# A change to a kernel

A Trainium2 kernel in raw Bass. Each change is traced through the code before it is run; then its result is given, and at the end why.

## The inputs

From the reference program:

~~~python
kernel_name = 'mk_seq_postln_d1_jaxref_r4_0c1eed'
~~~

The reference program's inputs, by name, type and shape:

~~~text
L0_attn_x: float32 [2, 2048, 256]
L0_attn_Wd: float32 [256, 256]
L0_attn_bd: float32 [256]
L0_attn_Wi: float32 [256, 256]
L0_attn_bi: float32 [256]
L0_attn_gamma: float32 [256]
L0_attn_beta: float32 [256]
L0_ffn_Wg: float32 [8, 256]
L0_ffn_routing_bias: float32 [8]
L0_ffn_W1: float32 [8, 682, 256]
L0_ffn_W2: float32 [8, 682, 256]
L0_ffn_W3: float32 [8, 256, 682]
L0_ffn_Ws1: float32 [682, 256]
L0_ffn_Ws2: float32 [682, 256]
L0_ffn_Ws3: float32 [256, 682]
~~~

## The kernel

This version passes the check below. Parts that the changes do not touch are left out, as marked.

~~~python
from contextlib import ExitStack
import numpy as np
import concourse.bass as bass
from concourse import mybir
P = 128
ALU = mybir.AluOpType
ACT = mybir.ActivationFunctionType
F32 = mybir.dt.float32
F16 = mybir.dt.float16
U32 = mybir.dt.uint32
AX_X = mybir.AxisListType.X
I32 = mybir.dt.int32
LN_EPS = 1e-5
TT = 512
JT = TT // P
TB = 256
JB = TB // P
XS = 16.0
WS = 64.0
def dims(H, D):
    full = H // P
    rem = H - full * P
    return full, rem, D // P
class Tally:
    def __init__(self, eng, sem, per_turn=0, turn=0):
        self.eng, self.sem, self.base, self.n = eng, sem, turn * per_turn, 0
    def add(self, ins):
        self.n += 1
        return ins.then_inc(self.sem, 1)
    def wait(self):
        self.eng.wait_ge(self.sem, self.base + self.n)
def build(nc, xT, x_tok, small, wpack, out):
    E1 = wpack.shape[0]
    E = E1 - 1
    K = 4
    N, D = x_tok.shape
    B = 2
    H = 682
    FC, REM, KD = dims(H, D)
    NC = FC + 1
    NT = N // P
    NSTEP = N // TT
    AHEAD = 2
    EARLY = NSTEP - AHEAD
    NS = N // TB
    S1 = 9
    S2 = NS - S1
    NR = K * N // TB + E
    MW = KD * (2 * FC + 1) * P
    DW = NC * D
    HVS = 4
    SLOTS = 3
    GS = 4
    FIELD_BITS = 7
    FIELD = 1 << FIELD_BITS
    R2 = 64
    BIG = 32768.0
    OG, OB, OR, OC, OGW = 0, D, 2 * D, 2 * D + E, 2 * D + E + 4
    OW = OGW + KD * E
    SM = OW + 2 * KD * D
    NG = K * N // P + E
    assert small.shape[1] == SM and KD == 2 and B == 2 and JB == 2 and NG * P < BIG
    assert HVS == 4 and NC == 6
    assert NT < FIELD and NR < FIELD and (NG + 1) * FIELD ** 2 < 1 << 24
    OWN = [[], [0, 1], [2], [3], [4], [], [5, 6]]
    EXTRA = [0, 2, 2, 3, 2, 0, 0]
    assert OWN[-1]
    assert len(EXTRA) == S2 and sum(EXTRA) == S1 and sorted(sum(OWN, [])) == list(range(S2))
    eo = nc.dram_tensor("rows_by_place", [NG * P, D], F32, kind="Internal").ap()
    xs = eo.bitcast(F16)
    ctx = ExitStack()
    with ctx:
        def sb(name, shape, dt):
            return ctx.enter_context(nc.sbuf_tensor(name, shape, dt))
        def sem(name):
            return ctx.enter_context(nc.semaphore(name))
        sm = sb("sm", [P, SM], F32)
        ident = sb("ident", [P, P], F32)
        tri = sb("tri", [P, P], F16)
        ones = sb("ones", [P, P], F16)
        zeros = sb("zeros", [P, D], F32)
        y = sb("y", [P, NT, D], F32)
        y_hl = sb("y_hl", [P, NT, 2, D], F16)
        work = sb("work", [P, 15, KD * TT], F32)
        def kt(n):
            return work[:, n, :].rearrange("p (k t) -> p k t", k=KD)
        def jd(n):
            return work[:, n, :].rearrange("p (j d) -> p j d", j=JT)
        xt, dec, inj, st, u, zr, yb = ([v(2 * n + b) for b in range(B)]
                                       for n, v in enumerate((kt, kt, kt, kt, jd, jd, jd)))
        yT = kt(14)
        hot = work[:, 10, :]
        hot2 = work[:, 11, :]
        SETW = (MW + DW) // (KD * TT) + 1
        assert 2 * SETW <= 10
        ident_h = sb("ident_h", [P, P], F16)
        neg_half = sb("neg_half", [P, JT], F32)
        carry = sb("carry", [P, B, KD], F32)
        stat = sb("stat", [P, 8, 6], F32)
        mv1 = [sb(f"mv1{b}", [P, JT, 2], F32) for b in range(B)]
        mv2 = [sb(f"mv2{b}", [P, JT, 2], F32) for b in range(B)]
        ve = sb("ve", [P, JT], F32)
        rs1 = [sb(f"rs1{b}", [P, JT], F32) for b in range(B)]
        rs2 = [sb(f"rs2{b}", [P, JT], F32) for b in range(B)]
        gate = sb("gate", [P, NT, E], F32)
        top = sb("top", [P, NT, 8], F32)
        topi = sb("topi", [P, NT, 8], U32)
        topf = sb("topf", [P, NT, K], F32)
        ex = sb("ex", [P, NT, E], F32)
        es = sb("es", [P, NT], F32)
        iota_e = sb("iota_e", [P, E], F32)
        iota_r = sb("iota_r", [P, 1], F32)
        mask = sb("mask", [P, NT, E], F32)
        mask_h = sb("mask_h", [P, NT, E], F16)
        seg = sb("seg", [P, E, NT], F32)
        tot = sb("tot", [P, E, NT], F32)
        inc = sb("inc", [P, E, NT], F32)
        key = sb("key", [P, NT, E], F32)
        wk = sb("wk", [P, NT, K], F32)
        place = sb("place", [P, K, NT], U32)
        one8 = sb("one8", [P, E], F32)
        cnt = sb("cnt", [P, 8, E], F32)
        cnt_i = sb("cnt_i", [P, 3, E], I32)
        pair_n = sb("pair_n", [P, E // 2], F32)
        blocks = sb("blocks", [P, E], I32)
        pairs = sb("pairs", [P, E // 2], I32)
        pad = sb("pad", [P, E], F32)
        pad2 = sb("pad2", [P, E], F32)
        pad_at = sb("pad_at", [P, E], U32)
        stage = sb("stage", [P, MW + DW], F32)
        wshared = sb("wshared", [P, 2 * (MW + DW)], F16)
        def weight_set(flat):
            return (flat[:, 0:2 * MW].rearrange("p (s n) -> p s n", s=2),
                    flat[:, 2 * MW:2 * (MW + DW)].rearrange("p (s n) -> p s n", s=2))
        wa, w3 = zip(*[weight_set(f) for f in
                       [work[:, w * SETW:(w + 1) * SETW, :].rearrange("p n f -> p (n f)").bitcast(F16)
                        for w in range(2)] + [wshared]])
        SH = 2
        rows = sb("rows", [P, JB, 2 * D], F16)
        xb = sb("xb", [P, 2, KD, TB], F16)
        sil = sb("sil", [P, SLOTS, TB], F32)
        g32 = sb("g32", [P, SLOTS, TB], F32)
        g_hi = sb("g_hi", [P, NC, TB], F16)
        g_lo = sb("g_lo", [P, FC, TB], F16)
        eb = sb("eb", [P, JB, D], F32)
        back = sb("back", [P, GS, D], F32)
        low_room = back
        assert GS == JT
        nmv = sb("nmv", [P, 8, 2], F32)
        nv = sb("nv", [P, 8], F32)
        nr = sb("nr", [P, 8], F32)
        na = sb("na", [P, 8], F32)
        nb = sb("nb", [P, 8], F32)
        psA = ctx.enter_context(nc.psum_tensor("psA", [P, 4, 512], F32))
        psB = ctx.enter_context(nc.psum_tensor("psB", [P, 2, 512], F32))
        psC = ctx.enter_context(nc.psum_tensor("psC", [P, 2, 512], F32))
        PO = 0
        small_loaded = sem("small_loaded")
        wdi_loaded = sem("wdi_loaded")
        passed = sem("passed")
        xT_loaded = [sem(f"xT_loaded{b}") for b in range(B)]
        x_loaded = [sem(f"x_loaded{b}") for b in range(B)]
        weights_loaded = sem("weights_loaded")
        bases_written = sem("bases_written")
        consts_ready = sem("consts_ready")
        pool_steps = sem("pool_steps")
        convert_steps = sem("convert_steps")
        scale_steps = sem("scale_steps")
        products_ready = sem("products_ready")
        products_read = sem("products_read")
        table_loaded = sem("table_loaded")
        dve_steps = sem("dve_steps")
        states_ready = sem("states_ready")
        states_turned = sem("states_turned")
        states_read = sem("states_read")
        moments1_ready = sem("moments1_ready")
        moments2_ready = sem("moments2_ready")
        rstd1_ready = sem("rstd1_ready")
        rstd2_ready = sem("rstd2_ready")
        residual_ready = sem("residual_ready")
        first_normed = sem("first_normed")
        y_ready = sem("y_ready")
        y_copied = sem("y_copied")
        y_high_ready = sem("y_high_ready")
        y_low_ready = sem("y_low_ready")
        y_scaled = sem("y_scaled")
        x_doubled = sem("x_doubled")
        yT_ready = sem("yT_ready")
        yT_turned = sem("yT_turned")
        logits_summed = sem("logits_summed")
        logits_ready = sem("logits_ready")
        shifted_ready = sem("shifted_ready")
        exps_ready = sem("exps_ready")
        route_steps = sem("route_steps")
        mask_ready = sem("mask_ready")
        ranks_ready = sem("ranks_ready")
        blocks_ready = sem("blocks_ready")
        places_ready = sem("places_ready")
        pad_places_ready = sem("pad_places_ready")
        row_weights_ready = sem("row_weights_ready")
        scattered = [sem(f"scattered{k}") for k in range(K)]
        pads_written = [sem(f"pads_written{n}") for n in range(2)]
        weight_set_ready = sem("weight_set_ready")
        up_weights_ready = sem("up_weights_ready")
        rows_loaded = sem("rows_loaded")
        spare_filled = sem("spare_filled")
        rows_turned = sem("rows_turned")
        xb_ready = sem("xb_ready")
        up_ready = sem("up_ready")
        silu_ready = sem("silu_ready")
        gated_ready = sem("gated_ready")
        gated_high_ready = sem("gated_high_ready")
        gated_low_ready = sem("gated_low_ready")
        down_ready = sem("down_ready")
        down_read = sem("down_read")
        rows_stored = sem("rows_stored")
        rows_gathered = [sem(f"rows_gathered{q}") for q in range(GS)]
        rows_added = sem("rows_added")
        lot_ready = sem("lot_ready")
        norm_steps = sem("norm_steps")
        groups_normed = sem("groups_normed")
        out_stored = sem("out_stored")
        block = ctx.enter_context(nc.Block())
        gamma = sm[:, OG:OG + D]
        beta = sm[:, OB:OB + D]
        rb = sm[:, OR:OR + E]
        bd = sm[:, OC:OC + 2]
        bi = sm[:, OC + 2:OC + 4]
        wg = sm[:, OGW:OGW + KD * E]
        wdi = sm[:, OW:OW + 2 * KD * D].rearrange("p (w k e) -> p w k e", w=2, k=KD)
        NCONST = 13
        steps = range(NSTEP)
        def tok(s):
            return (s % B) * (N // B) + s // B * TT
        def counted(eng, sem_, value):
            eng.wait_ge(sem_, value)
            eng.sem_inc(passed, 1)
        def one(ap, t):
            return ap[:, bass.ds(t, 1), :].rearrange("p a d -> p (a d)")
        moves_rows = (nc.sync, nc.scalar)
        def expert_row(eng, e):
            word = eng.value_load(blocks[0:1, bass.ds(e, 1)], min_val=1, max_val=(NG + 1) * FIELD ** 2 - 1)
            groups = eng.snap(word & (FIELD - 1), min_val=1, max_val=NT)
            first = eng.snap((word >> FIELD_BITS) & (FIELD - 1), min_val=0, max_val=NR)
            group = eng.snap(word >> (2 * FIELD_BITS), min_val=0, max_val=NG) if eng in moves_rows else None
            return eng.snap(groups >> 1), eng.snap(groups & 1), first, group
        def pair_rows(eng, p):
            if eng in moves_rows:
                return [expert_row(eng, 2 * p + w) for w in range(2)]
            word = eng.value_load(pairs[0:1, bass.ds(p, 1)], min_val=1, max_val=(NT + 1) * FIELD ** 2 - 1)
            first = eng.snap(word & (FIELD - 1), min_val=0, max_val=NR)
            n = [eng.snap((word >> FIELD_BITS) & (FIELD - 1), min_val=1, max_val=NT),
                 eng.snap(word >> (2 * FIELD_BITS), min_val=1, max_val=NT)]
            return [(eng.snap(n[0] >> 1), eng.snap(n[0] & 1), first, None),
                    (eng.snap(n[1] >> 1), eng.snap(n[1] & 1), eng.snap(first + ((n[0] + 1) >> 1)), None)]
        def expert_blocks(eng, row, run):
            full, half, first, group = row
            with eng.If(full > 0):
                with eng.Fori(0, full) as i:
                    run(TB, first + i, None if group is None else group + JB * i)
            with eng.If(half > 0):
                run(P, eng.snap(first + full), None if group is None else eng.snap(group + JB * full))
        def blocks_until(eng, e):
            full, half, first, _ = expert_row(eng, e)
            return eng.snap(eng.snap(first + full) + half)
        FINISH = [[S1 + q for q in OWN[i]] + list(range(sum(EXTRA[:i]), sum(EXTRA[:i + 1]))) for i in range(S2)]
        LOTS = [i for i in range(S2) if FINISH[i]]
        ORDER = []
        for i in range(S2):
            ORDER += [q for q in dict.fromkeys([S1 + i] + FINISH[i]) if q not in ORDER]
        assert sorted(ORDER) == list(range(NS))
        def experts(eng, run, first=None):
            with eng.Fori(0, E // 2) as p:
                pair = pair_rows(eng, p)
                for w in range(2):
                    if first:
                        first(2 * p + w)
                    expert_blocks(eng, pair[w], lambda T, b, group: run(w, T, b, group))
        @block.sync
        def _(sp):
            sp.dma_start(sm[:, OW:SM], small[:, OW:SM]).then_inc(wdi_loaded, 16)
            spare = K * N
            def fill_spare():
                sp.wait_ge(consts_ready, NCONST)
                sp.dma_start(eo[spare:NG * P, :].rearrange("(n p) d -> p n d", p=P),
                             zeros[:, :].unsqueeze(1).to_broadcast([P, NG - spare // P, D])).then_inc(spare_filled, 16)
            def load_shared(b, i):
                if not isinstance(b, int) or b > 0:
                    sp.wait_ge(rows_turned, b)
                sp.dma_start(rows[:, :, :], y_hl[:, bass.ds(JB * i, JB), :, :].rearrange("p j s d -> p j (s d)"))\
                    .then_inc(rows_loaded, 16)
            def load_turned(s):
                if s >= B:
                    sp.wait_ge(products_ready, 4 * (s - B) + 4)
                sp.dma_start(xt[s % B], xT[:, :, tok(s):tok(s) + TT]).then_inc(xT_loaded[s % B], 16)
            def load_residual(s):
                if s >= B:
                    sp.wait_ge(first_normed, s - B + 1)
                sp.dma_start(u[s % B], x_tok[tok(s):tok(s) + TT, :].rearrange("(j p) d -> p j d", p=P))\
                    .then_inc(x_loaded[s % B], 16)
            load_turned(0)
            sp.dma_start(sm[:, 0:OW], small[:, 0:OW]).then_inc(small_loaded, 16)
            load_turned(1)
            load_residual(0)
            load_residual(1)
            load_turned(2)
            for s in steps:
                if B <= s + 1 < NSTEP:
                    load_residual(s + 1)
                if s + AHEAD + 1 < NSTEP:
                    load_turned(s + AHEAD + 1)
                if s == 1:
                    fill_spare()
                if s == EARLY:
                    load_shared(0, 0)
            sp.wait_ge(y_low_ready, NSTEP)
            for i in range(1, S1):
                load_shared(i, i)
            sp.wait_ge(blocks_ready, 1)
            def load_rows(T, b, group):
                sp.wait_ge(rows_turned, S1 + b)
                r0 = nc.s_assert_within(sp.snap(group * P), 0, (NG - T // P) * P)
                sp.dma_start(rows[:, 0:T // P, :], xs[bass.ds(r0, T), :].rearrange("(j p) d -> p j d", p=P))\
                    .then_inc(rows_loaded, 16)
            for e in range(E):
                if e < K:
                    sp.wait_ge(scattered[e], 16 * NT)
                if e < 2:
                    sp.wait_ge(pads_written[e], 16 * (E - 1 if e else 1))
                expert_blocks(sp, expert_row(sp, e), load_rows)
            r = blocks_until(sp, E - 1)
            with sp.Fori(S1, NS) as i:
                load_shared(r + i, i)
        @block.gpsimd
        def _(pool):
            pool.memset(ident[:, :], 0.0).then_inc(bases_written, 1)
            pool.memset(tri[:, :], 1.0).then_inc(bases_written, 1)
            pool.memset(ident_h[:, :], 0.0).then_inc(bases_written, 1)
            pool.memset(seg[:, :, :], 1.0).then_inc(bases_written, 1)
            pool.wait_ge(bases_written, 4)
            pool.affine_select(out=ident[:, :], in_=ident[:, :], compare_op=ALU.not_equal, fill=1.0, base=0,
                               pattern=[[-1, P]], channel_multiplier=1).then_inc(consts_ready, 1)
            pool.affine_select(out=ident_h[:, :], in_=ident_h[:, :], compare_op=ALU.not_equal, fill=1.0, base=0,
                               pattern=[[-1, P]], channel_multiplier=1).then_inc(consts_ready, 1)
            pool.affine_select(out=tri[:, :], in_=tri[:, :], compare_op=ALU.is_gt, fill=0.0, base=0,
                               pattern=[[1, P]], channel_multiplier=-1).then_inc(consts_ready, 1)
            pool.memset(seg[:, :, 0:1], 0.0).then_inc(consts_ready, 1)
            pool.memset(ones[:, :], 1.0).then_inc(consts_ready, 1)
            pool.memset(one8[:, :], 1.0).then_inc(consts_ready, 1)
            pool.memset(zeros[:, :], 0.0).then_inc(consts_ready, 1)
            pool.memset(neg_half[:, :], -0.5).then_inc(consts_ready, 1)
            pool.memset(carry[:, :, :], 0.0).then_inc(consts_ready, 1)
            pool.memset(g_hi[:, :, :], 0.0).then_inc(consts_ready, 1)
            pool.memset(w3[SH][:, 1, FC * D:DW], 0.0).then_inc(consts_ready, 1)
            pool.iota(iota_e[:, :], pattern=[[1, E]], base=0, channel_multiplier=0,
                      allow_small_or_imprecise_dtypes=True).then_inc(consts_ready, 1)
            pool.iota(iota_r[:, :], pattern=[[P, 1]], base=0, channel_multiplier=1,
                      allow_small_or_imprecise_dtypes=True).then_inc(consts_ready, 1)
            pool.sem_inc(down_read, 1)
            pool.sem_inc(gated_ready, HVS)
            pool.sem_inc(gated_low_ready, SLOTS)
            pool.sem_inc(rows_stored, 16)
            pool.wait_ge(small_loaded, 16)
            pool.wait_ge(consts_ready, NCONST)
            t = Tally(pool, pool_steps)
            def rstd(mv, rs, mv_sem, s, rs_sem):
                pool.wait_ge(mv_sem, s + 1)
                t.add(pool.tensor_scalar(ve[:, :], mv[:, :, 1], 1.0, LN_EPS, ALU.mult, ALU.add))
                t.wait()
                t.add(pool.tensor_tensor(rs[:, :], ve[:, :], neg_half[:, :], ALU.pow))
                t.wait()
                pool.sem_inc(rs_sem, 1)
            def residual(s):
                b = s % B
                pool.wait_ge(x_doubled, s + 1)
                pool.tensor_tensor(u[b], u[b], beta.unsqueeze(1).to_broadcast([P, JT, D]), ALU.add)\
                    .then_inc(residual_ready, 1)
            def low_rows(s):
                b = s % B
                g0 = tok(s) // P
                pool.wait_ge(y_high_ready, s + 1)
                pool.wait_ge(y_scaled, s + 1)
                pool.tensor_tensor(y_hl[:, g0:g0 + JT, 1, :], low_room[:, :, :], y_hl[:, g0:g0 + JT, 0, :],
                                   ALU.subtract).then_inc(y_low_ready, 1)
            MP = MW // 4
            pieces = [(a * MP, MP) for a in range(4)] + [(MW, DW // 2), (MW + DW // 2, DW // 2)]
            def fetch(n):
                pool.dma_start(stage[:, :], wpack[n]).then_inc(weights_loaded, 16)
            def parts_of(w, a, m):
                return [(wa[w][:, i, a:a + m] if a < MW else w3[w][:, i, a - MW:a - MW + m]) for i in range(2)]
            def high_part(t, w, a, m):
                t.add(pool.tensor_scalar(parts_of(w, a, m)[0], stage[:, a:a + m], WS, 1.0, ALU.mult, ALU.mult))
                t.add(pool.tensor_scalar(stage[:, a:a + m], stage[:, a:a + m], WS, 1.0, ALU.mult, ALU.mult))
            def low_part(t, w, a, m):
                hi, lo = parts_of(w, a, m)
                full = m if a + m < MW + DW else m - D
                t.add(pool.tensor_tensor(lo[:, 0:full], stage[:, a:a + full], hi[:, 0:full], ALU.subtract))
                if full < m:
                    t.wait()
                    t.add(pool.tensor_tensor(lo[0:R2, full:m], stage[0:R2, a + full:a + m], hi[0:R2, full:m],
                                             ALU.subtract))
            residual(0)
            fetch(0)
            for s in steps:
                b = s % B
                rstd(mv1[b], rs1[b], moments1_ready, s, rstd1_ready)
                if s + 1 < NSTEP:
                    residual(s + 1)
                if 1 <= s <= len(pieces):
                    if s == 1:
                        pool.wait_ge(weights_loaded, 16)
                    high_part(t, SH, *pieces[s - 1])
                rstd(mv2[b], rs2[b], moments2_ready, s, rstd2_ready)
                if s:
                    low_rows(s - 1)
                if 1 <= s <= len(pieces):
                    low_part(t, SH, *pieces[s - 1])
                    if s == 4:
                        t.wait()
                        pool.sem_inc(up_weights_ready, 1)
                    if s == len(pieces):
                        t.wait()
                        pool.sem_inc(weight_set_ready, 1)
                        fetch(1)
            low_rows(NSTEP - 1)
            def convert(n, w):
                pool.wait_ge(weights_loaded, 16 * n + 16)
                t = Tally(pool, convert_steps, 3 * len(pieces) + 1, n - 1)
                for a, m in pieces:
                    high_part(t, w, a, m)
                t.wait()
                for a, m in pieces:
                    low_part(t, w, a, m)
                t.wait()
                pool.sem_inc(weight_set_ready, 1)
            pool.wait_ge(products_ready, 4 * NSTEP)
            pool.wait_ge(states_turned, 2 * NSTEP)
            pool.wait_ge(first_normed, NSTEP)
            pool.wait_ge(y_low_ready, NSTEP)
            for w in range(2):
                last = pool.memset(w3[w][:, 1, FC * D:DW], 0.0)
            last.then_inc(consts_ready, 1)
            pool.wait_ge(consts_ready, NCONST + 1)
            convert(1, 0)
            fetch(2)
            pool.wait_ge(places_ready, 1)
            pool.wait_ge(spare_filled, 16)
            for k in range(K):
                for n in range(NT):
                    pool.indirect_dma_start(
                        out=xs, out_offset=bass.IndirectOffsetOnAxis(ap=place[:, k, n:n + 1], axis=0),
                        in_=y_hl[:, n, :, :].rearrange("p s d -> p (s d)"), in_offset=None).then_inc(scattered[k], 16)
                if k < 2:
                    if k == 0:
                        pool.wait_ge(pad_places_ready, 1)
                    for e in ([0], range(1, E))[k]:
                        pool.indirect_dma_start(
                            out=xs, out_offset=bass.IndirectOffsetOnAxis(ap=pad_at[:, e:e + 1], axis=0),
                            in_=zeros[:, :].bitcast(F16), in_offset=None, bounds_check=NG * P - 1, oob_is_err=False)\
                            .then_inc(pads_written[k], 16)
                if k == 1:
                    convert(2, 1)
                    fetch(3)
            pool.wait_ge(blocks_ready, 1)
            t3 = Tally(pool, scale_steps)
            turn = [0]
            def gather(k, n):
                q = turn[0] % GS
                if turn[0] >= GS:
                    pool.wait_ge(rows_added, turn[0] - GS + 1)
                pool.indirect_dma_start(
                    out=back[:, q, :], out_offset=None, in_=eo,
                    in_offset=bass.IndirectOffsetOnAxis(ap=place[:, k, n:n + 1], axis=0)).then_inc(rows_gathered[q], 16)
                turn[0] += 1
            def add_rows(k, n, m):
                q = m % GS
                pool.wait_ge(rows_gathered[q], 16 * (m // GS + 1))
                t3.add(pool.tensor_scalar(back[:, q, :], back[:, q, :], wk[:, n, k:k + 1], 1.0, ALU.mult, ALU.mult))
                t3.wait()
                pool.tensor_tensor(y[:, n, :], y[:, n, :], back[:, q, :], ALU.add).then_inc(rows_added, 1)
            def combine(k):
                order = list(range(NT)) if k < K - 1 else [n for q in ORDER for n in range(q * JB, (q + 1) * JB)]
                for a, n in enumerate(order):
                    gather(k, n)
                    if a >= GS - 1:
                        add_rows(k, order[a - GS + 1], turn[0] - GS)
                for a in range(NT - GS + 1, NT):
                    add_rows(k, order[a], turn[0] - NT + a)
            pool.wait_ge(row_weights_ready, 1)
            for e in range(E):
                done = blocks_until(pool, e)
                if e + 2 < E:
                    counted(pool, down_ready, done + S1)
                    convert(e + 3, e % 2)
                    if e + 4 <= E:
                        fetch(e + 4)
                if e >= E - K:
                    counted(pool, rows_stored, done * 16 + 16)
                    combine(e - (E - K))
        @block.scalar
        def _(act):
            act.wait_ge(small_loaded, 16)
            def acts(s):
                b = s % B
                if s >= B:
                    act.wait_ge(states_ready, 2 * (s - B) + 2)
                for m in range(KD):
                    act.wait_ge(products_ready, 4 * s + 2 * m + 1)
                    act.activation(dec[b][:, m, :], psA[:, 2 * m, :], ACT.Sigmoid, bias=bd[:, m:m + 1])\
                        .then_inc(products_read, 1)
                    act.wait_ge(products_ready, 4 * s + 2 * m + 2)
                    act.activation(inj[b][:, m, :], psA[:, 2 * m + 1, :], ACT.Identity, bias=bi[:, m:m + 1])\
                        .then_inc(products_read, 1)
            def copies(s, rest=True):
                b = s % B
                g0 = tok(s) // P
                act.wait_ge(y_ready, s + 1)
                act.activation(y_hl[:, g0:g0 + JT, 0, :], yb[b], ACT.Copy, scale=XS).then_inc(y_high_ready, 1)
                if s:
                    act.wait_ge(y_low_ready, s)
                act.activation(low_room[:, :, :], yb[b], ACT.Copy, scale=XS).then_inc(y_scaled, 1)
                act.wait_ge(yT_turned, s + 1)
                act.activation(yT, psC[:, :, :], ACT.Copy).then_inc(yT_ready, 1)
                if rest:
                    copy_y(s)
            def copy_y(s):
                g0 = tok(s) // P
                act.activation(y[:, g0:g0 + JT, :], yb[s % B], ACT.Copy).then_inc(y_copied, 1)
            def twice(s):
                act.wait_ge(x_loaded[s % B], 16 * (s // B) + 16)
                act.activation(u[s % B], u[s % B], ACT.Copy, scale=2.0).then_inc(x_doubled, 1)
            for s in range(AHEAD):
                acts(s)
                if s < B:
                    twice(s)
            for s in steps:
                if B <= s + 1 < NSTEP:
                    twice(s + 1)
                if s:
                    copies(s - 1)
                if s + AHEAD < NSTEP:
                    acts(s + AHEAD)
            def ffn_block(g, T=TB, ahead=None, beside=None):
                def silu(c):
                    act.wait_ge(up_ready, NC * g + c + 1)
                    act.wait_ge(gated_ready, NC * g + c + 1 - SLOTS + HVS)
                    n = P if c < FC else REM
                    r0 = 0 if c < FC else R2
                    act.activation(sil[r0:r0 + n, c % SLOTS, 0:T], psA[0:n, c % HVS, 0:T], ACT.Silu,
                                   scale=1.0 / (XS * WS)).then_inc(silu_ready, 1)
                def high(c):
                    act.wait_ge(gated_ready, NC * g + c + 1 + HVS)
                    n = P if c < FC else REM
                    act.activation(g_hi[0:n, c, 0:T], g32[0:n, c % SLOTS, 0:T], ACT.Copy).then_inc(gated_high_ready, 1)
                first = SLOTS if ahead else 1
                for c in range(first):
                    silu(c)
                if ahead:
                    ahead()
                for c in range(first, NC):
                    if beside:
                        beside(c - 1)
                    if ahead:
                        high(c - first)
                        silu(c)
                    else:
                        silu(c)
                        high(c - first)
                for c in range(NC - first, NC):
                    high(c)
            def expert_rows(w, T, b, group):
                ffn_block(b + S1, T)
                act.wait_ge(down_ready, b + S1 + 1)
                act.wait_ge(rows_stored, 16 * b + 16)
                J = T // P
                act.activation(eb[:, 0:J, :], psB[:, 0:J, 0:D], ACT.Copy).then_inc(down_read, 1)
                act.wait_ge(down_read, b + S1 + 2)
                r0 = nc.s_assert_within(act.snap(group * P), 0, (NG - J) * P)
                act.dma_start(eo[bass.ds(r0, T), :].rearrange("(j p) d -> p j d", p=P), eb[:, 0:J, :])\
                    .then_inc(rows_stored, 16)
            ffn_block(0, ahead=lambda: copies(NSTEP - 1, rest=False))
            copy_y(NSTEP - 1)
            ffn_block(1)
            act.wait_ge(shifted_ready, 1)
            act.activation(ex[:, :, :], ex[:, :, :], ACT.Exp).then_inc(exps_ready, 1)
            act.activation(nmv[:, 0, 0:2], bd, ACT.Silu).then_inc(table_loaded, 1)
            act.wait_ge(table_loaded, 1)
            for g in range(2, S1):
                ffn_block(g)
            act.wait_ge(blocks_ready, 1)
            experts(act, expert_rows)
            r = blocks_until(act, E - 1)
            stored = [0]
            def norm_groups(lot, part, parts):
                if part == 0:
                    act.wait_ge(lot_ready, lot + 1)
                groups = list(enumerate(q * JB + j for q in FINISH[LOTS[lot]] for j in range(JB)))
                for a, n in groups[part * len(groups) // parts:(part + 1) * len(groups) // parts]:
                    act.activation(y[:, n, :], y[:, n, :], ACT.Identity, scale=nr[:, a:a + 1], bias=nb[:, a:a + 1])\
                        .then_inc(groups_normed, 1)
            def store(lot):
                act.wait_ge(groups_normed, JB * sum(len(FINISH[i]) for i in LOTS[:lot + 1]))
                pairs = FINISH[LOTS[lot]]
                for run in [[q for q in pairs if q >= S1], [q for q in pairs if q < S1]]:
                    if run:
                        q, m = run[0], len(run)
                        act.dma_start(out[q * TB:(q + m) * TB, :].rearrange("(j p) d -> p j d", p=P),
                                      y[:, q * JB:(q + m) * JB, :]).then_inc(out_stored, 16)
                        stored[0] += 1
            for i in range(S2):
                lot = LOTS.index(i - 2) if i - 2 in LOTS else None
                ffn_block(r + S1 + i, beside=None if lot is None else lambda c: norm_groups(lot, c, NC - 1))
                if lot is not None:
                    store(lot)
            for lot in [n for n, i in enumerate(LOTS) if i >= S2 - 2]:
                norm_groups(lot, 0, 1)
                store(lot)
            act.wait_ge(out_stored, 16 * stored[0])
        @block.tensor
        def _(pe):
            pe.wait_ge(wdi_loaded, 16)
            def products(s, ms=range(KD)):
                b = s % B
                pe.wait_ge(xT_loaded[b], 16 * (s // B) + 16)
                for m in ms:
                    for w in range(2):
                        q = 2 * m + w
                        if s:
                            pe.wait_ge(products_read, 4 * (s - 1) + q + 1)
                        for k in range(KD):
                            last = pe.matmul(psA[:, q, :], wdi[:, w, k, m * P:(m + 1) * P], xt[b][:, k, :],
                                             start=(k == 0), stop=(k == KD - 1))
                        last.then_inc(products_ready, 1)
            def states(s):
                b = s % B
                pe.wait_ge(states_ready, 2 * s + 2)
                for h in range(2):
                    if s:
                        pe.wait_ge(states_read, 2 * (s - 1) + h + 1)
                    for j in range(2):
                        for m in range(KD):
                            t0 = (2 * h + j) * P
                            last = pe.transpose(psB[:, h, j * D + m * P:j * D + (m + 1) * P],
                                                st[b][:, m, t0:t0 + P], ident[:, :])
                    last.then_inc(states_turned, 1)
            def y_turned(s):
                b = s % B
                pe.wait_ge(y_ready, s + 1)
                if s:
                    pe.wait_ge(logits_ready, s)
                for k in range(KD):
                    for j in range(JT):
                        last = pe.transpose(psC[:, k, j * P:(j + 1) * P], yb[b][:, j, k * P:(k + 1) * P], ident[:, :])
                last.then_inc(yT_turned, 1)
            def gates(s):
                pe.wait_ge(yT_ready, s + 1)
                for j in range(JT):
                    for k in range(KD):
                        last = pe.matmul(psC[:, 0, j * E:(j + 1) * E], yT[:, k, j * P:(j + 1) * P],
                                         wg[:, k * E:(k + 1) * E], start=(k == 0), stop=(k == KD - 1))
                last.then_inc(logits_summed, 1)
            def ranks():
                pe.wait_ge(mask_ready, 1)
                m = mask_h[:, :, :].rearrange("p t e -> p (t e)")
                pe.matmul(psC[:, 1, 0:NT * E], tri[:, :], m, start=True, stop=True)
                pe.matmul(psC[:, 1, NT * E:2 * NT * E], ones[:, :], m, start=True, stop=True).then_inc(ranks_ready, 1)
            def turn_rows(b, bank=psC[:, PO, :]):
                pe.wait_ge(rows_loaded, 16 * b + 16)
                turned = bank.bitcast(F16)
                for q in range(2 * KD):
                    for j in range(JB):
                        last = pe.transpose(turned[:, q * TB + j * P:q * TB + (j + 1) * P],
                                            rows[:, j, q * P:(q + 1) * P], ident_h[:, :])
                last.then_inc(rows_turned, 1)
            def up(w, g, chunks, T=TB, nxt=False):
                W = wa[w][:, :, :].rearrange("p s (k c n) -> p s k c n", k=KD, n=P)
                def side(dst, ci):
                    for k in range(KD):
                        for n, (ws, xs_) in enumerate([(0, 0), (0, 1), (1, 0)]):
                            last = pe.matmul(dst, W[:, ws, k, ci, :], xb[:, xs_, k, 0:T],
                                             start=(k == 0 and n == 0), stop=(k == KD - 1 and n == 2))
                    return last
# ... lines 683 to 709 left out
            def ffn_block(w, g, T=TB, nxt=True):
                up(w, g, range(NC), T, nxt)
                down(w, g, T)
# ... lines 713 to 758 left out
        def _(dve):
# ... lines 760 to 762 left out
            def scan(s, m):
                b = s % B
                dve.wait_ge(products_read, 4 * s + 2 * m + 2)
                if m == 0 and s >= B:
                    dve.wait_ge(states_turned, 2 * (s - B) + 2)
                if m == 0 and s:
                    t.wait()
                dve.tensor_tensor_scan(st[b][:, m, :], dec[b][:, m, :], inj[b][:, m, :], carry[:, b, m:m + 1],
                                       ALU.mult, ALU.add).then_inc(states_ready, 1)
                if m == KD - 1:
                    dve.wait_ge(states_ready, 2 * s + 2)
                    t.add(dve.tensor_copy(carry[:, b, :], st[b][:, :, TT - 1]))
# ... lines 775 to 808 left out
            def second_norm(s):
                b = s % B
                dve.wait_ge(rstd2_ready, s + 1)
                if s >= B:
                    dve.wait_ge(y_copied, s - B + 1)
                    dve.wait_ge(y_low_ready, s - B + 1)
                for j in range(JT):
                    ins = dve.tensor_scalar(yb[b][:, j, :], zr[b][:, j, :], mv2[b][:, j, 0:1], rs2[b][:, j:j + 1],
                                            ALU.subtract, ALU.mult)
                ins.then_inc(y_ready, 1)
            def logits(s):
                g0 = tok(s) // P
                dve.wait_ge(logits_summed, s + 1)
                dve.tensor_tensor(gate[:, g0:g0 + JT, :], psC[:, 0, 0:JT * E].rearrange("p (t e) -> p t e", e=E),
                                  rb.unsqueeze(1).to_broadcast([P, JT, E]), ALU.add).then_inc(logits_ready, 1)
            def te(ap):
                return ap.unsqueeze(1).to_broadcast([P, NT, E])
            ngroup, nfull, nblock, upto, b_upto, start, limit, tail = (cnt[:, n, :] for n in range(8))
            flat = "p e t -> p (e t)"
            def largest():
                dve.wait_ge(logits_ready, NSTEP)
                for n in range(NT):
                    ins = dve.max(top[:, n, :], gate[:, n, :])
                t.add(ins)
                t.wait()
                dve.tensor_tensor(ex[:, :, :], gate[:, :, :], top[:, :, 0:1].to_broadcast([P, NT, E]), ALU.subtract)\
                    .then_inc(shifted_ready, 1)
# ... lines 836 to 849 left out
            def count():
# ... lines 851 to 866 left out
                t.wait()
                t.add(dve.tensor_scalar(ngroup, cnt_i[:, 1, :], 1.0, None, ALU.max))
                t.wait()
                t.add(dve.tensor_tensor_scan(upto, one8[:, :], ngroup, 0.0, ALU.mult, ALU.add))
# ... lines 871 to 914 left out
            def weights():
                t.add(dve.tensor_scalar(limit, upto, float(P), None, ALU.mult))
                t.add(dve.tensor_tensor(pad[:, :], tail, iota_r[:, :].to_broadcast([P, E]), ALU.add))
                t.wait()
                t.add(dve.tensor_scalar(pad[:, :], pad[:, :], 1.0 - P, None, ALU.add))
                t.wait()
                t.add(dve.tensor_tensor(pad2[:, :], pad[:, :], limit, ALU.is_ge))
# ... lines 922 to 934 left out
            def split_x(b, bank=psC[:, PO, :]):
                dve.wait_ge(rows_turned, b + 1)
                dve.tensor_copy(xb[:, :, :, :].rearrange("p s k t -> p (s k t)"), bank.bitcast(F16))\
                    .then_inc(xb_ready, 1)
            def ffn_block(g, T=TB, nxt=True):
                def gated(c):
                    dve.wait_ge(gated_low_ready, NC * g + c + 1)
                    dve.wait_ge(silu_ready, NC * g + c + 1)
                    r0, n = (0, P) if c < FC else (R2, REM)
                    src = psA[:, c % HVS, TB:TB + T] if c < FC else psA[R2:R2 + REM, c % HVS, 0:T]
                    dve.scalar_tensor_tensor(g32[0:n, c % SLOTS, 0:T], src, 1.0 / (XS * WS),
                                             sil[r0:r0 + n, c % SLOTS, 0:T], ALU.mult, ALU.mult).then_inc(gated_ready, 1)
                def low(c):
                    dve.wait_ge(gated_high_ready, NC * g + c + 1)
                    if c < FC:
                        dst, n = g_lo[:, c, 0:T], P
                    else:
                        dst, n = g_hi[R2:R2 + REM, c, 0:T], REM
                    dve.tensor_tensor(dst, g32[0:n, c % SLOTS, 0:T], g_hi[0:n, c, 0:T], ALU.subtract)\
                        .then_inc(gated_low_ready, 1)
# ... lines 955 to 962 left out
            def add_shared(g, i):
                dve.wait_ge(down_ready, g + 1)
                for j in range(JB):
                    n = i * JB + j
                    ins = dve.scalar_tensor_tensor(one(y, n), psB[:, j, 0:D], 1.0 / WS, one(y, n), ALU.mult, ALU.add)
                ins.then_inc(down_read, 1)
# ... lines 969 to 996 left out
            def finish(lot, pairs):
# ... lines 998 to 1009 left out
                v, r_, a, mean = nv[:, 0:m], nr[:, 0:m], na[:, 0:m], nmv[:, 0:m, 0]
                t.add(dve.tensor_scalar(v, nmv[:, 0:m, 1], LN_EPS, None, ALU.add))
                t.wait()
                t.add(dve.tensor_single_scalar(a.bitcast(I32), v.bitcast(I32), 1, ALU.logical_shift_right))
# ... lines 1014 to 1037 left out
def pack(a):
    x = np.asarray(a["L0_attn_x"])
    B, T, D = x.shape
    x_tok = np.ascontiguousarray(x.reshape(B * T, D))
    xT = np.ascontiguousarray(x_tok.T.reshape(D // P, P, B * T).transpose(1, 0, 2))
    def cols(v):
        return np.asarray(v).reshape(D // P, P).T
    def rows(m):
        m = np.asarray(m)
        return m.reshape(D // P, P, -1).transpose(1, 0, 2).reshape(P, -1)
    small = np.concatenate(
        [np.broadcast_to(np.asarray(a[f"L0_attn_{n}"])[None], (P, D)) for n in ("gamma", "beta")]
        + [np.broadcast_to(np.asarray(a["L0_ffn_routing_bias"])[None], (P, a["L0_ffn_routing_bias"].shape[0]))]
        + [cols(a["L0_attn_bd"]), cols(a["L0_attn_bi"]), rows(np.asarray(a["L0_ffn_Wg"]).T)]
        + [rows(a["L0_attn_Wd"]), rows(a["L0_attn_Wi"])], axis=1)
    W1 = np.concatenate([np.asarray(a["L0_ffn_Ws1"])[None], np.asarray(a["L0_ffn_W1"])])
    W2 = np.concatenate([np.asarray(a["L0_ffn_Ws2"])[None], np.asarray(a["L0_ffn_W2"])])
    W3 = np.concatenate([np.asarray(a["L0_ffn_Ws3"])[None], np.asarray(a["L0_ffn_W3"])])
    E1, H, _ = W1.shape
    FC, REM, KD = dims(H, D)
# ... lines 1058 to 1069 left out
def kernel(**inputs):
    import concourse.bacc as bacc
    from concourse.bass_utils import run_bass_kernel_spmd
    arrays = pack(inputs)
    nc = bacc.Bacc("TRN2", target_bir_lowering=False, num_devices=1)
    args = [nc.dram_tensor(n, v.shape, mybir.dt.from_np(v.dtype), kind="ExternalInput").ap()
            for n, v in arrays.items()]
    out = nc.dram_tensor("out", arrays["x_tok"].shape, F32, kind="ExternalOutput").ap()
    build(nc, *args, out)
    r = run_bass_kernel_spmd(nc, [arrays], core_ids=[0])
    return r.results[0]["out"].reshape(inputs["L0_attn_x"].shape)
~~~

## The check

Each version is built for the chip and then run in the instruction-level simulator with its race detector on. The run must end, and the outputs must be finite and agree with the reference within bounds. A version can fail by a data race, a semaphore race, a deadlock, NaN or inf, wrong values, a read of memory that it has not written, or a refusal by the build. The simulator fills memory that was never written with NaN and refuses most reads of bytes that still belong to an earlier tile. The race detector takes semaphore waits and drains, with what follows from them, as order. Queue order serves between TensorE's matmuls and transposes, except in the row-tile case below; on another engine it does not order a compute instruction's write after an earlier compute instruction's read, whatever the distance. It also counts as data races, when nothing orders them, two engines on one PSUM bank and 32-partition quadrant, reads included; two matmuls from different row tiles of one tiling mode into one bank and quadrant; and two Pool instructions in which different Q7 cores both read or both write the same 16 partitions, the cores being counted from each operand's start partition. A wait on an engine's compute instruction covers its earlier compute instructions. Most reads of SBUF or PSUM bytes last written under another tensor's name are refused, padding included.

## Change 1, to the kernel above

~~~diff
--- before.py
+++ after.py
@@ -198,7 +198,7 @@
         places_ready = sem("places_ready")
         pad_places_ready = sem("pad_places_ready")
         row_weights_ready = sem("row_weights_ready")
-        scattered = [sem(f"scattered{k}") for k in range(K)]
+        scattered = [[sem(f"scattered{k}_{i}") for i in range(2)] for k in range(K)]
         pads_written = [sem(f"pads_written{n}") for n in range(2)]
         weight_set_ready = sem("weight_set_ready")
         up_weights_ready = sem("up_weights_ready")
@@ -324,7 +324,8 @@
                     .then_inc(rows_loaded, 16)
             for e in range(E):
                 if e < K:
-                    sp.wait_ge(scattered[e], 16 * NT)
+                    for i in range(2):
+                        sp.wait_ge(scattered[e][i], 16 * NT // 2)
                 if e < 2:
                     sp.wait_ge(pads_written[e], 16 * (E - 1 if e else 1))
                 expert_blocks(sp, expert_row(sp, e), load_rows)
@@ -447,9 +448,11 @@
             pool.wait_ge(spare_filled, 16)
             for k in range(K):
                 for n in range(NT):
+                    if n > 1:
+                        pool.wait_ge(scattered[k][n % 2], 16 * (n // 2))
                     pool.indirect_dma_start(
                         out=xs, out_offset=bass.IndirectOffsetOnAxis(ap=place[:, k, n:n + 1], axis=0),
-                        in_=y_hl[:, n, :, :].rearrange("p s d -> p (s d)"), in_offset=None).then_inc(scattered[k], 16)
+                        in_=y_hl[:, n, :, :].rearrange("p s d -> p (s d)"), in_offset=None).then_inc(scattered[k][n % 2], 16)
                 if k < 2:
                     if k == 0:
                         pool.wait_ge(pad_places_ready, 1)
~~~

### Trace

1. Hunks in order.
 - Hunk 1: `scattered` becomes K = 4 lists of two semaphores, named `scattered{k}_{i}`. That is eight where there were four.
 - Hunk 2, sync queue: `sp.wait_ge(scattered[e], 16 * NT)` becomes two waits, each for `16 * NT // 2`, for e < K.
 - Hunk 3, Pool queue: each indirect scatter with n > 1 first waits for `16 * (n // 2)` on `scattered[k][n % 2]`, and its increment goes to that same semaphore. Operands `place`, `y_hl` and `xs` are unchanged. No tile, bank or shape changes.

2. Constants. S1 = 9 and `len(EXTRA) == S2` gives S2 = 7, so NS = 16. With TB = 256, N = 4096, NT = 32 and NSTEP = 8. The new SP threshold is 16 * 32 // 2 = 256.

3. Names and budget. The printed list holds roughly 80 semaphores, and four more stay below the 256 on the core, of which some are reserved. The names `scattered0_0` to `scattered3_1` collide with none in the list. The inner comprehension reads `k` from the outer one, which Python allows.

4. Pool loop by hand, k = 0.
 - n = 0: no wait, increments `[0][0]`.
 - n = 1: no wait, increments `[0][1]`.
 - n = 2: waits `[0][0]` >= 16. The only increment issued on it is n = 0's 16, so the wait is met when n = 0 lands.
 - n = 3: waits `[0][1]` >= 16, met by n = 1.
 - n = 17: waits `[0][1]` >= 128. The issued odd values are 1, 3, ..., 15, eight DMAs, total 128.
 - n = 31: waits `[0][1]` >= 240. The odd values 1 to 29 are fifteen DMAs, total 240.
 - No threshold asks for more than has already been issued.

5. Can a wait be met by the wrong increments? The Trainium skill warns that a DMA's 16 increments come from engines finishing independently, so two DMAs in flight on one semaphore can fill each other's count. Here, before n is issued, the count on its semaphore must reach the full total of every earlier DMA on it. Thus at most one DMA is outstanding per semaphore, and a threshold that is a multiple of 16 equals the full sum issued so far. Partial completions cannot mix. The separate even and odd semaphores close this, since the two DMAs in flight never share one.

6. SP totals. Even n are 0 to 30, sixteen DMAs, 256; odd n likewise, 256. Waiting for both gives all 32 scatters of that k, the same coverage as 512 on the former single semaphore. Each threshold is the full final sum, so no subset can satisfy it. The loop name `i` in the sync function is a Python integer used before `with sp.Fori(S1, NS) as i`, which rebinds it; `load_rows` takes `b` and `group` and does not read `i`.

7. Does some other printed line still use `scattered[k]` as a semaphore? The gathers wait on `rows_gathered`, the pads increment `pads_written[k]`, and `counted` is called on `down_ready` and `rows_stored`. None does. The omitted tensor and vector lines do not show whether they name it, and nothing is assumed about them.

8. Could Pool stop forever? The new waits need only DMAs that Pool itself issued earlier. Their inputs are in place: `places_ready`, `spare_filled` and `y_low_ready` were waited for before the loop. Completion of a scatter needs no later Pool instruction and no other compute engine. The later `pad_places_ready` wait and `convert(2, 1)` come later than before, but no scatter depends on what they release, so there is no cycle.

9. Data order. Within k, the scatters write `xs` rows chosen by `place`; the new waits only add order between n and the scatters up to n − 2, and remove none. n and n + 1 remain unordered; whether their rows are disjoint rests on `places`, which is left out, but neither indices nor destinations changed. The zero fill still precedes the scatters through `spare_filled`. SP's row loads for expert e follow both halves of scatter e, and the pad waits remain. The scatters' reads of `y_hl` stay after `y_low_ready` at NSTEP, and no printed line writes `y_hl` afterwards.

10. Operand legality: `wait_ge` gets an integer from Python `n`, and the increment stays 16, as the Trainium skill requires of DMA semaphores. Nothing else changes for the build.

11. Weighing. No fault was found. The riskiest new access is the intermediate Pool wait on a DMA semaphore, and it is closed by `pool.wait_ge(scattered[k][n % 2], 16 * (n // 2))` standing before each increment of the same semaphore. The forecast is that the version passes, with only Pool's pacing altered.

Verdict before the run: it passes the check (chance of passing: 95 in 100).

### Result

The version passed the check. It also gave the right result on a Trainium2 chip.

## Why change 1 passed

A near version failed with a semaphore race:

~~~text
SemaphoreRace: Pool (I-1026) waits for semaphore $145 scattered0 >= 16, which can be met by Pool (I-1020) (incremented it to 16) and also by Pool (I-1023) (incremented it to 32): on hardware the wait may pass after either.
~~~

From that version to this one:

~~~diff
--- before.py
+++ after.py
@@ -199,5 +199,5 @@
         pad_places_ready = sem("pad_places_ready")
         row_weights_ready = sem("row_weights_ready")
-        scattered = [sem(f"scattered{k}") for k in range(K)]
+        scattered = [[sem(f"scattered{k}_{i}") for i in range(2)] for k in range(K)]
         pads_written = [sem(f"pads_written{n}") for n in range(2)]
         weight_set_ready = sem("weight_set_ready")
@@ -325,5 +325,6 @@
             for e in range(E):
                 if e < K:
-                    sp.wait_ge(scattered[e], 16 * NT)
+                    for i in range(2):
+                        sp.wait_ge(scattered[e][i], 16 * NT // 2)
                 if e < 2:
                     sp.wait_ge(pads_written[e], 16 * (E - 1 if e else 1))
@@ -449,8 +450,8 @@
                 for n in range(NT):
                     if n > 1:
-                        pool.wait_ge(scattered[k], 16 * (n - 1))
+                        pool.wait_ge(scattered[k][n % 2], 16 * (n // 2))
                     pool.indirect_dma_start(
                         out=xs, out_offset=bass.IndirectOffsetOnAxis(ap=place[:, k, n:n + 1], axis=0),
-                        in_=y_hl[:, n, :, :].rearrange("p s d -> p (s d)"), in_offset=None).then_inc(scattered[k], 16)
+                        in_=y_hl[:, n, :, :].rearrange("p s d -> p (s d)"), in_offset=None).then_inc(scattered[k][n % 2], 16)
                 if k < 2:
                     if k == 0:
~~~

The place most likely to break is the new wait inside the Pool loop. Two scatters are meant to be in flight, so a wait for an older one must not be met by a newer one.

`pool.wait_ge(scattered[k][n % 2], 16 * (n // 2))` keeps it right. Before scatter n is issued, `scattered[k][n % 2]` has been incremented only by the n // 2 earlier scatters of the same parity, whose full sum is 16 * (n // 2). The scatter still free to run, n − 1, counts on the other semaphore.

The near version waited with `pool.wait_ge(scattered[k], 16 * (n - 1))` on one shared semaphore. At n = 2 the threshold was 16 with scatters 0 and 1 both issued, 32 in all. The message says exactly that: `scattered0 >= 16` "can be met by Pool (I-1020) ... and also by Pool (I-1023)". I-1020 and I-1023 are likely the scatters n = 0 and n = 1.

The deciding rule stands in the message, and the Trainium skill's DMA page gives the same ground: DMAs need not complete in order, and two in flight on one semaphore can fill each other's count.

The sync queue waits for 256 on each of the two semaphores, sixteen scatters each, so all 32 are covered.

The trace in hindsight. Step 5 decided it: each threshold equals everything issued so far on that semaphore, so no partial count can mix. The counts of steps 2, 4 and 6 hold: NS = 16, NT = 32, 128 at n = 17, 240 at n = 31, 256 per semaphore at the end. One detail of step 7 is false: it says that the gathers wait on `rows_gathered`, but `gather` waits on `rows_added` and increments `rows_gathered`, on which `add_rows` waits. Its conclusion, that no other printed line uses `scattered`, stands. Step 7 left open whether left-out tensor or vector lines name `scattered`, and step 9 whether scatters n and n + 1 have disjoint rows, which rests on the left-out `places`. The pass settles both for the check on this input; the right result on the chip agrees with it but does not prove rows disjoint.

To carry over. When a change throttles DMAs by waiting on their completion semaphore, check that each threshold equals the full sum of increments already issued on that semaphore, or that each issued increment beyond it is ordered after those that the wait counts; otherwise a later DMA can meet the wait.
